# A change to a kernel

A Trainium2 kernel in Tile for eight cores. Each change is traced through the code before it is run; then its result is given, and at the end why.

## The inputs

From the reference program:

~~~python
kernel_name = 'mk_early_fusion_d1_tok_img256_r4_0d6dc0'
~~~

The reference program's inputs, by name, type and shape, before any split over the cores:

~~~text
x: bfloat16 [2, 64, 128, 64]
txt: bfloat16 [2, 128, 64]
L0_tok_W: bfloat16 [64, 1152]
L0_attn_W_qkv: bfloat16 [64, 192]
L0_attn_b_qkv: bfloat16 [192]
L0_attn_W_out: bfloat16 [64, 64]
L0_attn_b_out: bfloat16 [64]
L0_ffn_ln1_w: bfloat16 [64]
L0_ffn_ln2_w: bfloat16 [64]
L0_ffn_wq: bfloat16 [64, 64]
L0_ffn_wk: bfloat16 [32, 64]
L0_ffn_wv: bfloat16 [32, 64]
L0_ffn_wo: bfloat16 [64, 64]
L0_ffn_router_w: bfloat16 [8, 64]
L0_ffn_w1: bfloat16 [8, 170, 64]
L0_ffn_w2: bfloat16 [8, 64, 170]
L0_ffn_w3: bfloat16 [8, 170, 64]
~~~

## The kernel

This version passes the check below. Parts that the changes do not touch are left out, as marked.

~~~python
import numpy as np
import ml_dtypes
from concourse import mybir
import concourse.bass as bass
BF = mybir.dt.bfloat16
F32 = mybir.dt.float32
FR = mybir.dt.float32r
H16 = mybir.dt.float16
I32 = mybir.dt.int32
ET = mybir.EngineType
ALU = mybir.AluOpType
ACTF = mybir.ActivationFunctionType
AX = mybir.AxisListType
GROUPS = [list(range(8))]
NE, HID = 8, 170
ROUNDS = [[0, 2], [1, 3, 7], [4, 5, 6, 8]]
def input_shard_spec():
    return {}
def _width(kb):
    return 144 - 16 * kb
def _tables():
    bf = ml_dtypes.bfloat16
# ... lines 23 to 26 left out
    for a in range(7):
        for h in range(2):
            for p in range(8):
                t = 8 * h + p
                for f in range(9):
                    cb[a * 18 + f, h, p, a] = np.cos(2 * np.pi * f * t / 16) / 4
                    if 0 < f < 8:
                        cb[a * 18 + 9 + f, h, p, a] = -np.sin(2 * np.pi * f * t / 16) / 4
    k = np.cos(np.pi * np.arange(4) / 8)
    fac = 1 + np.arange(20000) / 20000
    v = (fac[:, None] * k / 4).astype(np.float32)
    fac = float(fac[np.argmin(np.abs(v.astype(np.float16).astype(np.float32) / v - 1).max(axis=1))])
    cb *= fac
    cs = cb[:, 1].sum(axis=1)
    t0 = np.concatenate([cb.reshape(128, 112), cs.reshape(128, 7)], axis=1).astype(np.float16)
    zs = np.zeros((128, 64), np.float32)
    for j in range(2):
        zs[32 * j + 16, 32 * j:32 * j + 32] = 1
    sv = np.zeros((128, 16), np.float32)
    for p in range(128):
        if p % 64 >= 48:
            sv[p, p % 64 - 48] = 1
    t1 = np.concatenate([ident, pm, pm, zs, sv], axis=1).astype(bf)
    gs = np.zeros((8, 4, 128), np.float32)
    for j in range(4):
        gs[2 * j + 1, j, 0:64] = 1
        gs[2 * j, j, 64:128] = 1
    t2 = gs.reshape(8, 512).astype(bf)
    k = np.arange(1152)
    kpos = (128 * (k // 128) + 16 * ((k % 16) // 2) + 2 * ((k % 128) // 16) + k % 2).astype(np.float32).reshape(1, 1152)
    pc = np.zeros((8, 128, 120), np.float32)
    inv = 1.0 / 10000.0 ** (np.arange(0, 16, 2, dtype=np.float32) / 16)
    for i in range(8):
        for t in range(3):
# ... lines 61 to 83 left out
PAIRS = [(0, 2), (4, 6), (1, 3), (5, 7)]
def kernel(tc, ins, outs):
    nc = tc.nc
    V, S, T, G, SY = nc.vector, nc.scalar, nc.tensor, nc.gpsimd, nc.sync
# ... lines 88 to 95 left out
    pid_s = SY.partition_id()
    pid_a = S.partition_id()
    pid_g = G.partition_id()
    MAN = {ET.PE, ET.Activation, ET.DVE}
    redo, redo2 = tc.alloc_semaphore("redo"), tc.alloc_semaphore("redo2")
    with tc.sbuf_pool(name="sb", bufs=1) as sb:
        def tile(name, shape, dt=BF):
            return sb.tile(shape, dt, name=name)
        EP5 = tile("EP5", [128, 1], F32)
        EP6 = tile("EP6", [128, 1], F32)
        EP11 = tile("EP11", [128, 1], F32)
        SHIFT = tile("SHIFT", [128, 1], F32)
        EP38 = tile("EP38", [128, 1], F32)
        Wn = tile("Wn", [126, 9, 64])
        Wl = tile("Wl", [18, 64])
        TB0 = tile("TB0", [128, 119], H16)
        TB1 = tile("TB1", [128, 336])
        GS = tile("GS", [8, 512])
        MK = tile("MK", [128, 9, 128], F32)
        PC = tile("PC", [128, 120], F32)
        X = tile("X", [128, 2, 16, 64])
        XL = tile("XL", [128, 2, 64])
        TX = tile("TX", [32, 64])
        Wqkv = tile("Wqkv", [64, 192])
        Wout = tile("Wout", [64, 64])
        BQ = tile("BQ", [128, 192])
        BV = tile("BV", [64, 1])
        BO = tile("BO", [64, 1])
        LN = tile("LN", [128, 2])
        WQ3 = tile("WQ3", [128, 64])
        WO = tile("WO", [64, 64])
        RW = tile("RW", [8, 64])
        WA = tile("WA", [128, 8, 2, 64])
        WB = tile("WB", [64, 8, 2, 64])
        W2 = tile("W2", [64, 8, 192])
        WS = tile("WS", [128, 2, 64])
        HT = tile("HT", [128, 3, 128], F32)
        QC = tile("QC", [64, 2, 32])
        YNC = tile("YNC", [64, 2, 2, 128], H16)
        RK = tile("RK", [128, 3, 2, 4, 16], H16)
        RQ = tile("RQ", [128, 3, 2, 2, 4, 16], H16)
        VA = tile("VA", [128, 2, 9, 96], FR)
        ONE = tile("ONE", [128, 1])
        WOP = tile("WOP", [64, 2, 2, 32])
        OUT = tile("OUT", [128, 128])
        OUTC = tile("OUTC", [16, 128])
        PL1 = tile("PL1", [64, 2, 66])
        IDR = tile("IDR", [128, 128], FR)
        IDH = tile("IDH", [128, 128], H16)
        IDF = tile("IDF", [128, 128], F32)
        IDD = tile("IDD", [128, 64], F32)
        ZS = tile("ZS", [64, 64], FR)
        KQ = tile("KQ", [128, 2], F32)
        RHS1 = tile("RHS1", [128, 320], F32)
        RHS2 = tile("RHS2", [64, 192], F32)
        CVO = tile("CVO", [64, 1], F32)
        BQF = tile("BQF", [128, 192], F32)
        WO2 = tile("WO2", [64, 2, 64])
        RWT = tile("RWT", [64, 8], F32)
        W13 = tile("W13", [128, 8, 192])
        W2A = tile("W2A", [128, 8, 64])
        W2B = tile("W2B", [128, 4, 64])
        with tc.manual_schedule(engines=MAN | {ET.SP}):
            G.memset(EP5[:], 1e-5)
            G.memset(EP6[:], 1e-6)
            G.memset(EP11[:], 1e-11)
            G.memset(SHIFT[:], -4.0)
            G.memset(EP38[:], 1.2e-38)
            W = ins["L0_tok_W"]
            x2 = x.rearrange("b c t v -> c b t v")
            SY.dma_start(out=Wn[:], in_=W[0:63, :].rearrange("(g a) (f c) -> (a f) g c", a=7, f=18))
            SY.dma_start(out=Wl[:], in_=W[63:64, :].rearrange("a (f c) -> (a f) c", f=18))
            S.dma_start(out=TB0[:], in_=t0_d[:, :])
            S.dma_start(out=PC[:], in_=pc_d[bass.ds(pid_a, 1), :, :].rearrange("a p f -> (a p) f"))
            SY.dma_start(out=X[0:64], in_=x2[:, :, bass.ds(pid_s * 16, 16), :])
            S.dma_start(out=X[64:128, :, 0:8, :], in_=x2[:, :, bass.ds(pid_a * 16 + 8, 8), :])
            halo = 16 * ((pid_g + 1) % 8)
            G.dma_start(out=X[64:128, :, 8:16, :], in_=x2[:, :, bass.ds(halo, 8), :])
            S.preload_act_table_set("natural_log_exp_and_others")
            SY.dma_start(out=TB1[:], in_=t1_d[:, :])
            G.dma_start(out=Wqkv[:], in_=ins["L0_attn_W_qkv"][:, :])
            tv = txt.rearrange("b (t i u) c -> b t i u c", i=8, u=2)
            SY.dma_start(out=TX[:], in_=tv[:, :, bass.ds(pid_s, 1), :, :].rearrange("b t i u c -> b t (i u) c"))
            SY.dma_start(out=XL[64:128], in_=x2[:, :, 127, :])
            G.dma_start(out=Wout[:], in_=ins["L0_attn_W_out"][:, :])
            G.dma_start(out=BQ[:], in_=ins["L0_attn_b_qkv"][:].unsqueeze(0).to_broadcast([128, 192]))
# ... lines 182 to 219 left out
            G.tensor_copy(PdF[:], Pd)
            G.memset(W2[:, :, 170:192], 0.0)
            G.dma_start(out=W2[:, :, 0:170], in_=ins["L0_ffn_w2"].rearrange("e c h -> c e h"))
            G.memset(RK[:], 0.0)
            G.memset(RQ[:], 0.0)
            G.memset(KQ[:], 0.0)
            G.memset(WOP[:], 0.0)
            G.tensor_copy(WOP[:, :, :, 0:16], WO[:].rearrange("p (g a d) -> p a g d", a=2, g=2))
            G.tensor_copy(ZS[:], TB1[0:64, 256:320])
            pp_cm = tc.psum_pool(name="p1", bufs=1)
            pp = pp_cm.__enter__()
            def pa(shape, dt=F32, tag="a", bufs=3):
                return pp.tile(shape, dt, tag=tag, bufs=bufs, name=tag)
            WP = pa([128, 8, 64])
            WSP = pa([128, 64])
            for h in range(2):
                for g in range(9):
# ... lines 237 to 241 left out
            WE = tile("WE", [128, 8, 2, 64])
            S.activation(WE[:, :, 0, :], WP[:], ACTF.Copy, scale=unscale)
            V.scalar_tensor_tensor(WE[:, 0:4, 1, :], in0=WP[:, 0:4], scalar=unscale, in1=WE[:, 0:4, 0, :], op0=ALU.mult, op1=ALU.subtract)
            V.scalar_tensor_tensor(WE[:, 4:8, 1, :], in0=WP[:, 4:8], scalar=unscale, in1=WE[:, 4:8, 0, :], op0=ALU.mult, op1=ALU.subtract)
# ... lines 246 to 248 left out
            HP = [pa([128, 128]), pa([128, 128])]
            def tokens(n, p0, p1):
                for p in range(p0, p1):
                    T.matmul(HP[n][:], lhsT=WE[:, p].rearrange("q a o -> q (a o)"), rhs=X[:, :, 8 * n + p, :], start=p == 0, stop=n == 0 and p == 7)
# ... lines 253 to 268 left out
            TXP = pa([64, 32], BF, tag="w", bufs=2)
# ... lines 270 to 285 left out
            PS1 = [pp.tile([128, 320], F32, tag="tri", bufs=3, name="PS1") for t in range(3)]
# ... lines 287 to 298 left out
            lnf = tile("lnf", [128, 2], F32)
# ... lines 300 to 303 left out
            WQT = tile("WQT", [64, 128], F32)
# ... lines 305 to 310 left out
            T.matmul(w_ps5[:], lhsT=PdF[:, 0:64], rhs=WQT[:], start=True, stop=True)
            S.copy(RHS2[:, 0:128], w_ps5[:])
            G.tensor_copy(RHS2[:, 128:192], RHS1[0:64, 256:320])
            for b in range(1):
                wo_ps = pa([64, 2, 64], BF, tag="w", bufs=2)
                for a in range(2):
                    T.transpose(wo_ps[:, a, :], WOP[:, a].rearrange("p g d -> p (g d)"), id64)
                S.copy(WO2[:], wo_ps[:])
            rw_ps = pa([64, 8], BF, tag="w", bufs=2)
            T.transpose(rw_ps[:], RW[:], ident[0:8, 0:8])
            S.activation(RWT[:], rw_ps[:], ACTF.Copy, scale=lnf[0:64, 1:2])
            def expert_weights(e2):
                wp = pa([128, 2, 192], BF, tag="w", bufs=2)
                for k in range(2):
                    e = 2 * e2 + k
                    T.transpose(wp[:, k, 0:128], WA[:, e].rearrange("p a c -> p (a c)"), ident)
                    T.transpose(wp[:, k, 128:192], WB[:, e].rearrange("p a c -> p (a c)"), id64)
                S.activation(W13[:, 2 * e2:2 * e2 + 2, :], wp[:], ACTF.Copy, scale=lnf[:, 1:2])
            expert_weights(0)
            QKV = tile("QKV", [128, 3, 192], H16)
            S2t = tile("S2t", [128, 3, 2, 64])
# ... lines 332 to 336 left out
            rk4 = tile("rk4", [128, 5], F32)
            V.tensor_scalar(rk4[:, 0:3], sums[:, :, 1], 1e-7, None, op0=ALU.add)
            V.reciprocal(rk4[:, 0:3], rk4[:, 0:3])
            V.tensor_tensor(rk4[:, 3:5], rk4[:, 2:3].to_broadcast([128, 2]), PC[:, 114:116], op=ALU.mult)
# ... lines 341 to 347 left out
            BB = tile("BB", [128, 3, 64], F32)
# ... lines 349 to 352 left out
            KV = [KVa, KVb]
# ... lines 354 to 359 left out
            for t in range(2):
                for b in range(2):
                    sl = slice(64 * b, 64 * b + 64)
                    T.matmul(KV[b][:, 64:65], lhsT=K2s[sl, t, :], rhs=ONE[sl], start=False, stop=False, skip_group_check=True)
            for b in range(2):
                T.matmul(KV[b][:, 64:65], lhsT=K2s[0:32, 2 + b, :], rhs=ONE[0:32], start=False, stop=True, skip_group_check=True)
            V.tensor_copy(PL1[:, 0, 0:65], KVa[:, 0:65])
            S.copy(PL1[:, 1, 0:65], KVb[:, 0:65])
            EV1 = tile("EV1", [64, 8, 132])
            with tc.collective(replica_groups=GROUPS, shared_outs=[EV1[:]], sems=1) as cc:
                (s1,) = cc.sems
                n = cc.remote_dma_broadcast_einops(EV1[:], PL1[:].rearrange("p a f -> p (a f)"), remote_sem=s1, repeat="R p f -> S p R f")
                cc.wait_inc(s1, n, acquire=[EV1[:]])
            expert_weights(1)
            H1P = [pa([64, 160]), pa([64, 128])]
            h1 = [H1P[0][:, 0:128], H1P[1][:], H1P[0][:, 128:160]]
            for t in range(3):
                m = 128 if t < 2 else 32
                T.matmul(h1[t], lhsT=IDD[:], rhs=HT[:, t, 0:m], start=t < 2, stop=False, skip_group_check=True)
                T.matmul(h1[t], lhsT=BB[:, t, :], rhs=IDF[:, 0:m], start=False, stop=False, skip_group_check=True)
            for t in range(3):
                V.scalar_tensor_tensor(S2t[:, t, 0, :], in0=QKV[:, t, 0:64], scalar=1.0, in1=QKV[:, t, 0:64], op0=ALU.mult, op1=ALU.mult, accum_out=sums[:, t, 0:1])
            q4s = tile("q4s", [128, 3], F32)
            den = tile("den", [128, 3], F32)
            for t in range(3):
                S.activation(sqj[:], S2t[:, t, 0, :], ACTF.Square, accum_out=q4s[:, t:t + 1])
            V.tensor_scalar(den[:], sums[:, :, 0], 1e-7, 1e-12, op0=ALU.add, op1=ALU.mult)
            S.activation(q4s[:], q4s[:], ACTF.Ln, bias=EP38[:])
            S.activation(q4s[:], q4s[:], ACTF.Exp, scale=0.5)
            V.tensor_tensor(den[:], q4s[:], den[:], op=ALU.max)
            V.reciprocal(den[:], den[:])
            Q2 = tile("Q2", [128, 3, 64])
            V.tensor_tensor(Q2[:], S2t[:, :, 0, :], den[:].unsqueeze(2).to_broadcast([128, 3, 64]), op=ALU.mult)
            QTP = pa([64, 3, 128], BF)
            for t in range(3):
                T.transpose(QTP[:, t, :], Q2[:, t, :], ident)
            Q2T = tile("Q2T", [64, 3, 128])
            S.copy(Q2T[:], QTP[:])
            for b in range(2):
                S.copy(QC[:, b, 16 * b:16 * b + 16], QTP[:, 2, 16 * b:16 * b + 16])
            M2P = pa([64, 2, 64], tag="w", bufs=2)
            for b in range(2):
                for r in range(8):
# ... lines 403 to 422 left out
            PS2 = [pp.tile([128, 192], F32, tag="tri", bufs=3, name="PS2") for t in range(3)]
            for t in range(3):
                T.matmul(PS2[t][:], lhsT=H1T[:, t, :], rhs=RHS2[:], start=True, stop=True)
            var2 = tile("var2", [128, 3], F32)
            r2 = tile("r2", [128, 3], F32)
            sc = tile("sc", [128, 3], F32)
            for t in range(3):
                S.activation(sqj[:], PS2[t][:, 128:192], ACTF.Square, accum_out=var2[:, t:t + 1])
            S.activation(sc[:], var2[:], ACTF.Ln, bias=EP11[:], scale=1.000001)
            S.activation(sc[:], sc[:], ACTF.Exp, scale=-0.5)
            rot = tile("rot", [128, 3, 6, 2, 2, 8], F32)
            ra = tile("ra", [128, 3, 6, 2, 8], F32)
            for t in range(3):
                V.tensor_tensor(rot[:, t].rearrange("p h s u d -> p h s (u d)"), PS2[t][:, 0:96].rearrange("p (h d) -> p h d", h=6).unsqueeze(2).to_broadcast([128, 6, 2, 16]),
                                PC[:, 32 * t:32 * t + 32].rearrange("p (s d) -> p s d", s=2).unsqueeze(1).to_broadcast([128, 6, 2, 16]), op=ALU.mult)
            for h0, h1_ in ((4, 6), (0, 4)):
# ... lines 439 to 452 left out
            KTP = [pa([128, 160], H16), pa([128, 128], H16)]
# ... lines 454 to 457 left out
            PL2 = tile("PL2", [128, 2, 144], H16)
            def by_query(dst, n):
                return dst[:, :, 0:128].rearrange("p b (v n) -> p n b v", n=2)[:, n]
            def by_batch(src):
                return src.rearrange("p (b v) -> p b v", b=2)
            V.tensor_copy(by_query(PL2, 0), by_batch(KTP[0][:, 0:128]))
# ... lines 464 to 474 left out
            V.tensor_copy(RQv[:, :, :, 0, :], qf[:])
            S.copy(RQv[:, :, :, 1, :], qf[:])
            V.tensor_tensor(RQv[:, :, :, 2, :], qf[:], RQv[:, :, :, 0, :], op=ALU.subtract)
            V.tensor_reduce(n2[:, 0:6], kq2[:, 0:6, :], axis=AX.X, op=ALU.add)
            G.tensor_tensor(kq2[:, 6:18, :], qf[:].rearrange("p t h d -> p (t h) d"), qf[:].rearrange("p t h d -> p (t h) d"), op=ALU.mult)
            V.tensor_reduce(KQ[:, 0:1], n2[:, 0:6], axis=AX.X, op=ALU.max)
            QT = tile("QT", [128, 2, 2, 144], H16)
            RQf = RQ[:].rearrange("p t a g u d -> p t a (g u d)")
            QP = [pa([128, 320], H16), pa([128, 256], H16)]
            for a in range(2):
# ... lines 485 to 487 left out
            for a in range(2):
                V.tensor_copy(by_query(QT[:, :, a, :], 0), by_batch(QP[0][:, 128 * a:128 * a + 128]))
                S.copy(by_query(QT[:, :, a, :], 1), by_batch(QP[1][:, 128 * a:128 * a + 128]))
                V.tensor_copy(QT[:, :, a, 128:144], by_batch(QP[0][:, 256 + 32 * a:288 + 32 * a]))
            S.activation(r2[:], var2[:], ACTF.Ln, bias=EP5[:])
            S.activation(r2[:], r2[:], ACTF.Exp, scale=-0.5)
            EVK = tile("EVK", [128, 8], F32)
            with tc.collective(replica_groups=GROUPS, shared_outs=[EVK[:]], sems=1) as cc:
                (s4,) = cc.sems
                n = cc.remote_dma_broadcast_einops(EVK[:].unsqueeze(2), KQ[:, 0:1], remote_sem=s4, repeat="R p f -> S p R f")
                cc.wait_inc(s4, n, acquire=[EVK[:]])
            hc2 = tile("hc2", [128, 3, 64], F32)
            for t in range(3):
                S.copy(hc2[:, t, :], PS2[t][:, 128:192])
            expert_weights(2)
            expert_weights(3)
            gx = tile("gx", [128, 3, 64], F32)
            w2p = pa([128, 8, 64], BF, tag="w", bufs=2)
            for e in range(8):
                T.transpose(w2p[:, e, :], W2[:, e, 0:128], id64)
            S.copy(W2A[:], w2p[:])
            w2q = pa([128, 4, 64], BF, tag="w", bufs=2)
            for j, (ea, eb) in enumerate(PAIRS):
                T.transpose(w2q[0:64, j, :], W2[:, ea, 128:192], id64)
                T.transpose(w2q[64:128, j, :], W2[:, eb, 128:192], id64)
            S.copy(W2B[:], w2q[:])
            pp_cm.__exit__(None, None, None)
            pp_cm = tc.psum_pool(name="p2", bufs=1)
            pp = pp_cm.__enter__()
            G.memset(VA[:, 0].bitcast(F32), 0.0)
            G.memset(VA[:, 1].bitcast(F32), 0.0)
            G.memset(VA[:, :, :, 16:17].bitcast(F32), 1.0)
            G.memset(VA[:, :, :, 80:81].bitcast(F32), 1.0)
            G.memset(YNC[:], 0.0)
            G.dma_start(out=MK[:].rearrange("p k f -> p (k f)"), in_=kp_d[:, :].to_broadcast([128, 1152]))
            KT = tile("KT", [128, 2, 9, 128], H16)
            def kt_copy(eng, b, k0, k1):
                (eng.copy if eng is S else eng.tensor_copy)(
                    KT[:, b, k0:k1, :].rearrange("p k (r u) -> p k r u", u=16),
                    EV2[:, :, 144 * b + 16 * k0:144 * b + 16 * k1].rearrange("p r (k u) -> p k r u", u=16))
            kt_copy(V, 0, 0, 3)
            kt_copy(S, 0, 3, 6)
            kt_copy(V, 0, 6, 9)
            kt_copy(G, 1, 0, 5)
            kt_copy(G, 1, 5, 9)
            YP = [pp.tile([64, 2, 144], F32, name="YP%d" % b) for b in range(2)]
            SP_, PT, OFF = {}, {}, {}
            def scores(b, rd):
                sp = pp.tile([128, 2, 512], F32, name="sp", tag="sp", bufs=2)
                off, offs = 0, []
                for kb in ROUNDS[rd]:
                    w = _width(kb)
                    for g in range(2):
                        T.matmul(sp[:, g, off:off + 2 * w], lhsT=KT[64 * g:64 * g + 64, b, kb, :],
                                 rhs=QT[64 * g:64 * g + 64, b, :, 16 * kb:144], start=True, stop=True)
                    offs.append(off)
                    off += 2 * w
                SP_[b, rd], OFF[b, rd] = sp, (offs, off)
            def probs(b, rd):
                offs, used = OFF[b, rd]
                pt = sb.tile([128, 2, 512], FR, name="pt", tag="pt", bufs=3)
                S.activation(pt[:, :, 0:used], SP_[b, rd][:, :, 0:used], ACTF.Exp, bias=SHIFT[:])
                for kb, o in zip(ROUNDS[rd], offs):
                    blk = pt[:, :, o:o + 2 * _width(kb)].rearrange("p g (a q) -> p g a q", a=2)[:, :, :, 0:16]
                    V.tensor_tensor(blk, blk, PC[:, 98:114].unsqueeze(1).unsqueeze(1).to_broadcast([128, 2, 2, 16]), op=ALU.mult)
                PT[b, rd] = pt
            def values(b):
                vp = [pp.tile([128, 9, 16], F32, name="vp%d" % g, tag="m", bufs=2) for g in range(2)]
                for kb in range(9):
                    for g in range(2):
                        sl = slice(64 * g, 64 * g + 64)
                        T.matmul(vp[g][:, kb, :], lhsT=KT[sl, b, kb, :], rhs=TB1[sl, 320:336], start=True, stop=True)
                for g in range(2):
                    V.tensor_copy(VA[:, b, :, 64 * g:64 * g + 16], vp[g][:])
            def outputs(b, rd):
                for kb, o in zip(ROUNDS[rd], OFF[b, rd][0]):
                    w = _width(kb)
                    for g in (1, 0):
                        T.matmul(YP[b][0:64 if g else 32, :, 16 * kb:144], lhsT=VA[:, b, kb, 32 * g:32 + 64 * g], rhs=PT[b, rd][:, g, o:o + 2 * w],
                                 start=(kb, g) == (0, 1), stop=(kb, g) == (8, 0), skip_group_check=True)
            YN = tile("YN", [64, 2, 2, 144], H16)
            YS = tile("YS", [64, 2, 2, 144], FR)
            ZR = tile("ZR", [64, 2, 2, 144], F32)
            def normalise(b):
                zp = [pp.tile([64, 144], F32, name="zp%d" % a, tag="m", bufs=2) for a in range(2)]
                for a in range(2):
                    V.tensor_copy(YS[:, b, a, :], YP[b][:, a, :])
                    T.matmul(zp[a][:], lhsT=ZS[:], rhs=YS[:, b, a, :], start=True, stop=True)
                    S.activation(ZR[:, b, a, :], zp[a][:], ACTF.Ln)
                for a in range(2):
                    S.activation(ZR[:, b, a, :], ZR[:, b, a, :], ACTF.Exp, scale=-1.0)
                    V.tensor_tensor(YN[:, b, a, :], YS[:, b, a, :], ZR[:, b, a, :], op=ALU.mult)
            KQ2 = tile("KQ2", [128, 2], F32)
            kqm = tile("kqm", [1, 2], F32)
            safe = tile("safe", [1, 1], I32)
# ... lines 583 to 585 left out
            values(0)
            for k in range(6):
                probs(*order[k])
                if k == 0:
                    for t in range(3):
                        V.tensor_scalar(gx[:, t, :], hc2[:, t, :], r2[:, t:t + 1], 8.0, op0=ALU.mult, op1=ALU.mult)
                if k + 2 < 6:
                    scores(*order[k + 2])
                if k == 1:
                    V.tensor_reduce(n2[:, 6:18], kq2[:, 6:18, :], axis=AX.X, op=ALU.add)
                    V.tensor_reduce(KQ2[:, 1:2], n2[:, 6:18], axis=AX.X, op=ALU.max)
                    V.tensor_reduce(KQ2[:, 0:1], EVK[:], axis=AX.X, op=ALU.max)
                if k == 2:
                    values(1)
                    kqt = pp.tile([1, 2, 128], F32, name="kqt", tag="m", bufs=2)
                    for u in range(2):
                        T.matmul(kqt[:, u, :], lhsT=KQ2[:, u:u + 1], rhs=IDF[:], start=True, stop=True)
                    V.tensor_reduce(kqm[:], kqt[:], axis=AX.X, op=ALU.max)
                    V.tensor_tensor(kqm[:, 0:1], kqm[:, 0:1], kqm[:, 1:2], op=ALU.mult)
                    V.tensor_scalar(safe[:], kqm[:, 0:1], SAFE2, None, op0=ALU.is_le)
                if k == 5:
                    normalise(0)
                outputs(*order[k])
                if k == 4:
                    is_safe = nc.values_load(safe[:], min_val=0, max_val=1)
            s8 = pp.tile([128, 2, 512], F32, name="s8", tag="sp", bufs=2)
            s8v = s8[:].rearrange("p a (k f) -> p (a k) f", f=128)
            s1_ = pp.tile([128, 288], F32, name="s1_", tag="m", bufs=2)
            MKC = tile("MKC", [16, 9, 128], F32)
            junk = tile("junk", [128, 8, 128], F32)
            RM = [tile("RM0", [128, 2, 4, 2], F32), tile("RMC", [16, 2, 4, 2], F32)]
            NM = [tile("NM0", [128, 2, 4], F32), tile("NMC", [16, 2, 4], F32)]
            NMT = tile("NMT", [4, 2, 144], F32)
            NB = tile("NB", [128, 2, 2, 2, 144], F32)
            ptr = tile("ptr", [128, 2, 512], FR)
            count = [0]
            def do(eng, method, *args, wait=True, **kw):
                if count[0] and wait:
                    eng.wait_ge(redo, count[0])
                getattr(eng, method)(*args, **kw).then_inc(redo, 1)
                count[0] += 1
            count2 = [0]
            def do2(eng, method, *args, wait=True, **kw):
                if count2[0] and wait:
                    eng.wait_ge(redo2, count2[0])
                getattr(eng, method)(*args, **kw).then_inc(redo2, 1)
                count2[0] += 1
            with tc.If(is_safe < 1):
                with tc.tile_critical(name="rowmax"):
# ... lines 635 to 637 left out
                    for b in range(2):
                        for g in range(2):
                            sl = slice(64 * g, 64 * g + 64)
                            for a in range(2):
                                for u, (q0, m, mk) in enumerate(((0, 128, MK), (128, 16, MKC))):
                                    for h in range(2):
                                        do(T, "matmul", s8[0:m, h, :], lhsT=QT[sl, b, a, q0:q0 + m], rhs=KT[sl, b, 4 * h:4 * h + 4, :], start=True, stop=True, wait=h == 0)
                                    do(T, "matmul", s1_[0:m, 0:128], lhsT=QT[sl, b, a, q0:q0 + m], rhs=KT[sl, b, 8, :], start=True, stop=True, wait=False)
                                    do(V, "tensor_tensor_reduce", junk[0:m], s8v[0:m], mk[0:m, 0:8, :], 1.0, -3.0e38, ALU.add, ALU.max, RM[u][:, a, 2 * b + g, 0:1])
                                    do(V, "tensor_tensor_reduce", junk[0:m, 0, :], s1_[0:m, 0:128], mk[0:m, 8, :], 1.0, -3.0e38, ALU.add, ALU.max, RM[u][:, a, 2 * b + g, 1:2])
# ... lines 648 to 657 left out
            with tc.If(is_safe < 1):
                with tc.tile_critical(name="redo"):
                    for b, rd in order:
                        offs, used = OFF[b, rd]
                        for k, (kb, o) in enumerate(zip(ROUNDS[rd], offs)):
                            w = _width(kb)
                            for g in range(2):
                                do2(T, "matmul", s8[:, g, o:o + 2 * w], lhsT=KT[64 * g:64 * g + 64, b, kb, :],
                                    rhs=QT[64 * g:64 * g + 64, b, :, 16 * kb:144], start=True, stop=True, wait=k == 0 and g == 0)
                        for kb, o in zip(ROUNDS[rd], offs):
                            sv = s8[:, :, o:o + 2 * _width(kb)].rearrange("p g (a q) -> p g a q", a=2)
# ... lines 669 to 674 left out
                        for k, (kb, o) in enumerate(zip(ROUNDS[rd], offs)):
                            w = _width(kb)
                            for g in (1, 0):
                                do2(T, "matmul", YP[b][0:64 if g else 32, :, 16 * kb:144], lhsT=VA[:, b, kb, 32 * g:32 + 64 * g], rhs=ptr[:, g, o:o + 2 * w],
                                    start=(kb, g) == (0, 1), stop=(kb, g) == (8, 0), skip_group_check=True, wait=k == 0 and g == 1)
                    s2v = s1_[0:64, :].rearrange("p (a q) -> p a q", a=2)
                    do2(V, "tensor_copy", YS[:, 0], YP[0][:])
                    do2(T, "matmul", s2v, lhsT=ZS[:], rhs=YS[:, 0], start=True, stop=True)
                    do2(S, "activation", ZR[:, 0], s2v, ACTF.Ln)
                    do2(S, "activation", ZR[:, 0], ZR[:, 0], ACTF.Exp, scale=-1.0)
                    do2(V, "tensor_tensor", YN[:, 0], YS[:, 0], ZR[:, 0], op=ALU.mult)
            normalise(1)
            for b in range(2):
                V.tensor_copy(YNC[:, b, :, 16 * b:16 * b + 16], YN[:, b, :, 128:144])
            op_ = pp.tile([128, 3, 64], F32, name="op_", tag="m", bufs=2)
            for n in range(2):
                for b in range(2):
                    for a in range(2):
                        T.matmul(op_[64 * b:64 * b + 64, n, :], lhsT=YN[:, b, a, n:128:2], rhs=WO2[:, a, :], start=a == 0, stop=a == 1, skip_group_check=True)
            for b in range(2):
                for a in range(2):
                    T.matmul(op_[:, 2, :], lhsT=YNC[:, b, a, :], rhs=WO2[:, a, :], start=(a, b) == (0, 0), stop=(a, b) == (1, 1), skip_group_check=True)
            xr = tile("xr", [128, 3, 64], F32)
            V.tensor_tensor(xr[:], op_[:], gx[:], op=ALU.add)
            pp_cm.__exit__(None, None, None)
            pp_cm = tc.psum_pool(name="p3", bufs=1)
# ... lines 701 to 711 left out
            acc = pp.tile([128, 4, 64], F32, name="acc")
# ... lines 713 to 716 left out
            ftp = [pp.tile([64, 160], F32, name="ftp0", tag="a", bufs=3), pp.tile([64, 128], F32, name="ftp1", tag="a", bufs=3)]
# ... lines 718 to 723 left out
            FTR = tile("FTR", [64, 3, 128], F32)
# ... lines 725 to 734 left out
            LP = pp.tile([128, 3, 8], F32, name="LP", tag="a", bufs=3)
# ... lines 736 to 740 left out
            E = tile("E", [128, 3, 8], F32)
            EM = tile("EM", [128, 3, 8], F32)
# ... lines 743 to 754 left out
            GF = tile("GF", [128, 4, 288])
            WGT = tile("WGT", [8, 288])
            def parts_of(c):
                kind, idx = chunks[c]
                return [(idx, 0, 128)] if kind == "A" else [(PAIRS[idx][0], 0, 64), (PAIRS[idx][1], 64, 64)]
            SIL, HPS = {}, {}
            def up(c):
                hp = pp.tile([128, 2, 512], F32, name="hp", tag="hp", bufs=2)
                for u in range(2):
                    lo = 0 if chunks[c + u][0] == "A" else 128
                    for e, q0, m in parts_of(c + u):
                        bb = 0 if e % 2 == 0 else 64
                        T.matmul(hp[q0:q0 + m, u, 0:288], lhsT=W13[bb:bb + 64, e, lo:lo + m], rhs=FT2[bb:bb + 64, :], start=True, stop=True)
                sil = sb.tile([128, 2, 288], BF, name="sil", tag="sil", bufs=3)
                S.activation(sil[:], hp[:, :, 0:288], ACTF.Silu)
                SIL[c], SIL[c + 1] = sil[:, 0, :], sil[:, 1, :]
            def gate(j):
                gp = pp.tile([128, 288], F32, name="gp", tag="a", bufs=3)
                T.matmul(gp[:], lhsT=GS[:, 128 * j:128 * j + 128], rhs=WGT[:], start=True, stop=True)
                V.tensor_tensor(GF[:, j, :], FT2[:], gp[:], op=ALU.mult)
            H3, HH = {}, {}
            def lin(c):
                h3s = [pp.tile([128, 288], F32, name="h3", tag="a", bufs=3) for u in range(2)]
# ... lines 778 to 786 left out
                for u in range(2):
                    hh = sb.tile([128, 288], BF, name="hh", tag="hh", bufs=4)
                    V.tensor_tensor(hh[:], SIL[c + u], h3s[u][:], op=ALU.mult)
                    HH[c + u] = hh
            def down(c):
                kind, idx = chunks[c]
                w2 = W2A[:, idx, :] if kind == "A" else W2B[:, idx, :]
                hh = HH[c]
                for t in range(2):
                    T.matmul(acc[:, t, :], lhsT=hh[:, 128 * t:128 * t + 128], rhs=w2, start=False, stop=c == 11, skip_group_check=True)
                for u in range(2):
                    T.matmul(acc[0:16, 2 + u, :], lhsT=hh[:, 256 + u:288:2], rhs=w2, start=False, stop=c == 11, skip_group_check=True)
            up(0)
            up(2)
            wgp = pp.tile([8, 288], BF, name="wgp", tag="a", bufs=3)
# ... lines 802 to 822 left out
            EVC = tile("EVC", [16, 8, 128])
# ... lines 824 to 834 left out
~~~

## The check

Each version is built for the chip and then run in the instruction-level simulator with its race detector on. The run must end, and the outputs must be finite and agree with the reference within bounds. A version can fail by a data race, a semaphore race, a deadlock, NaN or inf, wrong values, a read of memory that it has not written, or a refusal by the build. The simulator fills memory that was never written with NaN and refuses most reads of bytes that still belong to an earlier tile. Tile gives a tile its slot at its first write; tiles of one tag take their slots in the order in which the code first writes them, while other ready work may be reordered; a deadlock over slots is found when the kernel is built.

## Change 1, to the kernel above

~~~diff
--- before.py
+++ after.py
@@ -42,10 +42,10 @@
     zs = np.zeros((128, 64), np.float32)
     for j in range(2):
         zs[32 * j + 16, 32 * j:32 * j + 32] = 1
-    sv = np.zeros((128, 16), np.float32)
+    sv = np.zeros((128, 32), np.float32)
     for p in range(128):
         if p % 64 >= 48:
-            sv[p, p % 64 - 48] = 1
+            sv[p, 16 * (p // 64) + p % 64 - 48] = 1
     t1 = np.concatenate([ident, pm, pm, zs, sv], axis=1).astype(bf)
     gs = np.zeros((8, 4, 128), np.float32)
     for j in range(4):
@@ -104,12 +104,14 @@
         EP5 = tile("EP5", [128, 1], F32)
         EP6 = tile("EP6", [128, 1], F32)
         EP11 = tile("EP11", [128, 1], F32)
+        LN8 = tile("LN8", [128, 1], F32)
         SHIFT = tile("SHIFT", [128, 1], F32)
         EP38 = tile("EP38", [128, 1], F32)
+        FZ = tile("FZ", [128, 512])
         Wn = tile("Wn", [126, 9, 64])
         Wl = tile("Wl", [18, 64])
         TB0 = tile("TB0", [128, 119], H16)
-        TB1 = tile("TB1", [128, 336])
+        TB1 = tile("TB1", [128, 352])
         GS = tile("GS", [8, 512])
         MK = tile("MK", [128, 9, 128], F32)
         PC = tile("PC", [128, 120], F32)
@@ -156,22 +158,24 @@
         W2A = tile("W2A", [128, 8, 64])
         W2B = tile("W2B", [128, 4, 64])
         with tc.manual_schedule(engines=MAN | {ET.SP}):
+            V.memset(FZ[:], 0.0)
             G.memset(EP5[:], 1e-5)
             G.memset(EP6[:], 1e-6)
             G.memset(EP11[:], 1e-11)
             G.memset(SHIFT[:], -4.0)
+            G.memset(LN8[:], float(np.log(8.0)))
             G.memset(EP38[:], 1.2e-38)
             W = ins["L0_tok_W"]
             x2 = x.rearrange("b c t v -> c b t v")
             SY.dma_start(out=Wn[:], in_=W[0:63, :].rearrange("(g a) (f c) -> (a f) g c", a=7, f=18))
             SY.dma_start(out=Wl[:], in_=W[63:64, :].rearrange("a (f c) -> (a f) c", f=18))
             S.dma_start(out=TB0[:], in_=t0_d[:, :])
+            S.preload_act_table_set("natural_log_exp_and_others")
             S.dma_start(out=PC[:], in_=pc_d[bass.ds(pid_a, 1), :, :].rearrange("a p f -> (a p) f"))
             SY.dma_start(out=X[0:64], in_=x2[:, :, bass.ds(pid_s * 16, 16), :])
-            S.dma_start(out=X[64:128, :, 0:8, :], in_=x2[:, :, bass.ds(pid_a * 16 + 8, 8), :])
+            SY.dma_start(out=X[64:128, :, 0:8, :], in_=x2[:, :, bass.ds(pid_s * 16 + 8, 8), :])
             halo = 16 * ((pid_g + 1) % 8)
             G.dma_start(out=X[64:128, :, 8:16, :], in_=x2[:, :, bass.ds(halo, 8), :])
-            S.preload_act_table_set("natural_log_exp_and_others")
             SY.dma_start(out=TB1[:], in_=t1_d[:, :])
             G.dma_start(out=Wqkv[:], in_=ins["L0_attn_W_qkv"][:, :])
             tv = txt.rearrange("b (t i u) c -> b t i u c", i=8, u=2)
@@ -228,8 +232,13 @@
             G.tensor_copy(ZS[:], TB1[0:64, 256:320])
             pp_cm = tc.psum_pool(name="p1", bufs=1)
             pp = pp_cm.__enter__()
-            def pa(shape, dt=F32, tag="a", bufs=3):
+            def pa(shape, dt=F32, tag="a", bufs=2):
                 return pp.tile(shape, dt, tag=tag, bufs=bufs, name=tag)
+            wtile = [pp.tile([128, 512], F32, tag="warm", bufs=1, name="warm")]
+            def warm(*cols):
+                for n in cols:
+                    T.matmul(wtile[0][:, 0:n], lhsT=FZ[:, 0:128], rhs=FZ[:, 0:n], start=True, stop=True, skip_group_check=True)
+            warm(512, 512, 512)
             WP = pa([128, 8, 64])
             WSP = pa([128, 64])
             for h in range(2):
@@ -319,13 +328,16 @@
             rw_ps = pa([64, 8], BF, tag="w", bufs=2)
             T.transpose(rw_ps[:], RW[:], ident[0:8, 0:8])
             S.activation(RWT[:], rw_ps[:], ACTF.Copy, scale=lnf[0:64, 1:2])
-            def expert_weights(e2):
+            def expert_weights(e2, eng=None):
                 wp = pa([128, 2, 192], BF, tag="w", bufs=2)
                 for k in range(2):
                     e = 2 * e2 + k
                     T.transpose(wp[:, k, 0:128], WA[:, e].rearrange("p a c -> p (a c)"), ident)
                     T.transpose(wp[:, k, 128:192], WB[:, e].rearrange("p a c -> p (a c)"), id64)
-                S.activation(W13[:, 2 * e2:2 * e2 + 2, :], wp[:], ACTF.Copy, scale=lnf[:, 1:2])
+                if eng is V:
+                    V.tensor_scalar(W13[:, 2 * e2:2 * e2 + 2, :], wp[:], lnf[:, 1:2], None, op0=ALU.mult)
+                else:
+                    S.activation(W13[:, 2 * e2:2 * e2 + 2, :], wp[:], ACTF.Copy, scale=lnf[:, 1:2])
             expert_weights(0)
             QKV = tile("QKV", [128, 3, 192], H16)
             S2t = tile("S2t", [128, 3, 2, 64])
@@ -370,7 +382,6 @@
                 (s1,) = cc.sems
                 n = cc.remote_dma_broadcast_einops(EV1[:], PL1[:].rearrange("p a f -> p (a f)"), remote_sem=s1, repeat="R p f -> S p R f")
                 cc.wait_inc(s1, n, acquire=[EV1[:]])
-            expert_weights(1)
             H1P = [pa([64, 160]), pa([64, 128])]
             h1 = [H1P[0][:, 0:128], H1P[1][:], H1P[0][:, 128:160]]
             for t in range(3):
@@ -379,6 +390,9 @@
                 T.matmul(h1[t], lhsT=BB[:, t, :], rhs=IDF[:, 0:m], start=False, stop=False, skip_group_check=True)
             for t in range(3):
                 V.scalar_tensor_tensor(S2t[:, t, 0, :], in0=QKV[:, t, 0:64], scalar=1.0, in1=QKV[:, t, 0:64], op0=ALU.mult, op1=ALU.mult, accum_out=sums[:, t, 0:1])
+            expert_weights(1, V)
+            expert_weights(2, V)
+            expert_weights(3, V)
             q4s = tile("q4s", [128, 3], F32)
             den = tile("den", [128, 3], F32)
             for t in range(3):
@@ -390,7 +404,7 @@
             V.reciprocal(den[:], den[:])
             Q2 = tile("Q2", [128, 3, 64])
             V.tensor_tensor(Q2[:], S2t[:, :, 0, :], den[:].unsqueeze(2).to_broadcast([128, 3, 64]), op=ALU.mult)
-            QTP = pa([64, 3, 128], BF)
+            QTP = pa([64, 3, 128], BF, tag="w")
             for t in range(3):
                 T.transpose(QTP[:, t, :], Q2[:, t, :], ident)
             Q2T = tile("Q2T", [64, 3, 128])
@@ -430,6 +444,9 @@
                 S.activation(sqj[:], PS2[t][:, 128:192], ACTF.Square, accum_out=var2[:, t:t + 1])
             S.activation(sc[:], var2[:], ACTF.Ln, bias=EP11[:], scale=1.000001)
             S.activation(sc[:], sc[:], ACTF.Exp, scale=-0.5)
+            S.activation(r2[:], var2[:], ACTF.Ln, bias=EP5[:])
+            S.activation(r2[:], r2[:], ACTF.Exp, scale=-0.5, bias=LN8[:])
+            gx = tile("gx", [128, 3, 64], F32)
             rot = tile("rot", [128, 3, 6, 2, 2, 8], F32)
             ra = tile("ra", [128, 3, 6, 2, 8], F32)
             for t in range(3):
@@ -478,6 +495,15 @@
             V.tensor_reduce(n2[:, 0:6], kq2[:, 0:6, :], axis=AX.X, op=ALU.add)
             G.tensor_tensor(kq2[:, 6:18, :], qf[:].rearrange("p t h d -> p (t h) d"), qf[:].rearrange("p t h d -> p (t h) d"), op=ALU.mult)
             V.tensor_reduce(KQ[:, 0:1], n2[:, 0:6], axis=AX.X, op=ALU.max)
+            w2p = pa([128, 8, 64], BF, tag="w", bufs=2)
+            for e in range(8):
+                T.transpose(w2p[:, e, :], W2[:, e, 0:128], id64)
+            S.copy(W2A[:], w2p[:])
+            w2q = pa([128, 4, 64], BF, tag="w", bufs=2)
+            for j, (ea, eb) in enumerate(PAIRS):
+                T.transpose(w2q[0:64, j, :], W2[:, ea, 128:192], id64)
+                T.transpose(w2q[64:128, j, :], W2[:, eb, 128:192], id64)
+            S.copy(W2B[:], w2q[:])
             QT = tile("QT", [128, 2, 2, 144], H16)
             RQf = RQ[:].rearrange("p t a g u d -> p t a (g u d)")
             QP = [pa([128, 320], H16), pa([128, 256], H16)]
@@ -489,28 +515,13 @@
                 V.tensor_copy(by_query(QT[:, :, a, :], 0), by_batch(QP[0][:, 128 * a:128 * a + 128]))
                 S.copy(by_query(QT[:, :, a, :], 1), by_batch(QP[1][:, 128 * a:128 * a + 128]))
                 V.tensor_copy(QT[:, :, a, 128:144], by_batch(QP[0][:, 256 + 32 * a:288 + 32 * a]))
-            S.activation(r2[:], var2[:], ACTF.Ln, bias=EP5[:])
-            S.activation(r2[:], r2[:], ACTF.Exp, scale=-0.5)
             EVK = tile("EVK", [128, 8], F32)
             with tc.collective(replica_groups=GROUPS, shared_outs=[EVK[:]], sems=1) as cc:
                 (s4,) = cc.sems
                 n = cc.remote_dma_broadcast_einops(EVK[:].unsqueeze(2), KQ[:, 0:1], remote_sem=s4, repeat="R p f -> S p R f")
                 cc.wait_inc(s4, n, acquire=[EVK[:]])
-            hc2 = tile("hc2", [128, 3, 64], F32)
-            for t in range(3):
-                S.copy(hc2[:, t, :], PS2[t][:, 128:192])
-            expert_weights(2)
-            expert_weights(3)
-            gx = tile("gx", [128, 3, 64], F32)
-            w2p = pa([128, 8, 64], BF, tag="w", bufs=2)
-            for e in range(8):
-                T.transpose(w2p[:, e, :], W2[:, e, 0:128], id64)
-            S.copy(W2A[:], w2p[:])
-            w2q = pa([128, 4, 64], BF, tag="w", bufs=2)
-            for j, (ea, eb) in enumerate(PAIRS):
-                T.transpose(w2q[0:64, j, :], W2[:, ea, 128:192], id64)
-                T.transpose(w2q[64:128, j, :], W2[:, eb, 128:192], id64)
-            S.copy(W2B[:], w2q[:])
+            for t in range(3):
+                S.activation(gx[:, t, :], PS2[t][:, 128:192], ACTF.Copy, scale=r2[:, t:t + 1])
             pp_cm.__exit__(None, None, None)
             pp_cm = tc.psum_pool(name="p2", bufs=1)
             pp = pp_cm.__enter__()
@@ -530,6 +541,7 @@
             kt_copy(V, 0, 6, 9)
             kt_copy(G, 1, 0, 5)
             kt_copy(G, 1, 5, 9)
+            wtile[0] = pp.tile([128, 512], F32, tag="warm", bufs=1, name="warm")
             YP = [pp.tile([64, 2, 144], F32, name="YP%d" % b) for b in range(2)]
             SP_, PT, OFF = {}, {}, {}
             def scores(b, rd):
@@ -552,13 +564,10 @@
                     V.tensor_tensor(blk, blk, PC[:, 98:114].unsqueeze(1).unsqueeze(1).to_broadcast([128, 2, 2, 16]), op=ALU.mult)
                 PT[b, rd] = pt
             def values(b):
-                vp = [pp.tile([128, 9, 16], F32, name="vp%d" % g, tag="m", bufs=2) for g in range(2)]
+                vp = pp.tile([128, 9, 32], F32, name="vp", tag="m", bufs=1)
                 for kb in range(9):
-                    for g in range(2):
-                        sl = slice(64 * g, 64 * g + 64)
-                        T.matmul(vp[g][:, kb, :], lhsT=KT[sl, b, kb, :], rhs=TB1[sl, 320:336], start=True, stop=True)
-                for g in range(2):
-                    V.tensor_copy(VA[:, b, :, 64 * g:64 * g + 16], vp[g][:])
+                    T.matmul(vp[:, kb, :], lhsT=KT[:, b, kb, :], rhs=TB1[:, 320:352], start=True, stop=True)
+                V.tensor_copy(VA[:, b].rearrange("p k (g c) -> p k g c", c=16)[:, :, 0::4, :], vp[:].rearrange("p k (g c) -> p k g c", g=2))
             def outputs(b, rd):
                 for kb, o in zip(ROUNDS[rd], OFF[b, rd][0]):
                     w = _width(kb)
@@ -569,11 +578,12 @@
             YS = tile("YS", [64, 2, 2, 144], FR)
             ZR = tile("ZR", [64, 2, 2, 144], F32)
             def normalise(b):
-                zp = [pp.tile([64, 144], F32, name="zp%d" % a, tag="m", bufs=2) for a in range(2)]
+                zpt = pp.tile([64, 2, 144], F32, name="zp", tag="m", bufs=1)
+                zp = [zpt[:, a, :] for a in range(2)]
                 for a in range(2):
                     V.tensor_copy(YS[:, b, a, :], YP[b][:, a, :])
-                    T.matmul(zp[a][:], lhsT=ZS[:], rhs=YS[:, b, a, :], start=True, stop=True)
-                    S.activation(ZR[:, b, a, :], zp[a][:], ACTF.Ln)
+                    T.matmul(zp[a], lhsT=ZS[:], rhs=YS[:, b, a, :], start=True, stop=True)
+                    S.activation(ZR[:, b, a, :], zp[a], ACTF.Ln)
                 for a in range(2):
                     S.activation(ZR[:, b, a, :], ZR[:, b, a, :], ACTF.Exp, scale=-1.0)
                     V.tensor_tensor(YN[:, b, a, :], YS[:, b, a, :], ZR[:, b, a, :], op=ALU.mult)
@@ -586,31 +596,30 @@
             values(0)
             for k in range(6):
                 probs(*order[k])
-                if k == 0:
-                    for t in range(3):
-                        V.tensor_scalar(gx[:, t, :], hc2[:, t, :], r2[:, t:t + 1], 8.0, op0=ALU.mult, op1=ALU.mult)
                 if k + 2 < 6:
                     scores(*order[k + 2])
                 if k == 1:
                     V.tensor_reduce(n2[:, 6:18], kq2[:, 6:18, :], axis=AX.X, op=ALU.add)
                     V.tensor_reduce(KQ2[:, 1:2], n2[:, 6:18], axis=AX.X, op=ALU.max)
                     V.tensor_reduce(KQ2[:, 0:1], EVK[:], axis=AX.X, op=ALU.max)
-                if k == 2:
+                if k == 1:
                     values(1)
-                    kqt = pp.tile([1, 2, 128], F32, name="kqt", tag="m", bufs=2)
-                    for u in range(2):
-                        T.matmul(kqt[:, u, :], lhsT=KQ2[:, u:u + 1], rhs=IDF[:], start=True, stop=True)
+                if k == 3:
                     V.tensor_reduce(kqm[:], kqt[:], axis=AX.X, op=ALU.max)
                     V.tensor_tensor(kqm[:, 0:1], kqm[:, 0:1], kqm[:, 1:2], op=ALU.mult)
                     V.tensor_scalar(safe[:], kqm[:, 0:1], SAFE2, None, op0=ALU.is_le)
                 if k == 5:
                     normalise(0)
                 outputs(*order[k])
+                if k == 2:
+                    kqt = pp.tile([1, 2, 128], F32, name="kqt", tag="m", bufs=1)
+                    for u in range(2):
+                        T.matmul(kqt[:, u, :], lhsT=KQ2[:, u:u + 1], rhs=IDF[:], start=True, stop=True)
                 if k == 4:
                     is_safe = nc.values_load(safe[:], min_val=0, max_val=1)
             s8 = pp.tile([128, 2, 512], F32, name="s8", tag="sp", bufs=2)
             s8v = s8[:].rearrange("p a (k f) -> p (a k) f", f=128)
-            s1_ = pp.tile([128, 288], F32, name="s1_", tag="m", bufs=2)
+            s1_ = pp.tile([128, 288], F32, name="s1_", tag="m", bufs=1)
             MKC = tile("MKC", [16, 9, 128], F32)
             junk = tile("junk", [128, 8, 128], F32)
             RM = [tile("RM0", [128, 2, 4, 2], F32), tile("RMC", [16, 2, 4, 2], F32)]
@@ -686,7 +695,7 @@
             normalise(1)
             for b in range(2):
                 V.tensor_copy(YNC[:, b, :, 16 * b:16 * b + 16], YN[:, b, :, 128:144])
-            op_ = pp.tile([128, 3, 64], F32, name="op_", tag="m", bufs=2)
+            op_ = pp.tile([128, 3, 64], F32, name="op_", tag="m", bufs=1)
             for n in range(2):
                 for b in range(2):
                     for a in range(2):
~~~

### Trace

1. The hunks in order.
- `sv` grows to [128, 32] with a block diagonal.
- New SBUF tiles `LN8` and `FZ` appear, and `TB1` goes to 352 columns.
- `V.memset(FZ)` and `G.memset(LN8)` are added, the table preload moves, and the second X load moves from queue S to SY.
- `pa` default bufs goes from 3 to 2, and a `warm` bank with three matmuls is added.
- `expert_weights` gets a V path, and calls 1 to 3 are regrouped.
- `QTP` moves from tag "a" to tag "w".
- `r2` is computed earlier with bias ln 8, `hc2` goes, and `gx` is written by S.
- `w2p` and `w2q` move ahead of `QP`.
- Pool p2 gets a `warm` tile, and tag "m" drops to bufs 1.
- `values` and `normalise` use one bank each, and `kqt`, `values(1)` and the `kqm` chain move.

2. Selector widths. `TB1[:, 256:320]` stays `zs`, so columns 0 to 319 total 320 and `sv` adds 32, giving 352. The array `t1` widens with it. The declaration of `t1_d` is left out and is not guessed at. For p = 48, `sv[48, 0] = 1`; for p = 112, the column is 16 + 48 - 48 = 16; for p = 127 it is 31. All lie inside 32.

3. New `values`. `lhsT=KT[:, b, kb, :]` has K = 128 and M = 128, and `rhs=TB1[:, 320:352]` is 128 by 32. Output column 16g + c receives exactly row 64g + 48 + c of KT, which is what the two old half matmuls gave. The extra rows are multiplied by zero; could they be NaN? `kt_copy` writes all 128 partitions of KT for both batches and k 0..9, so they are data. The destination view has 96/16 = 6 groups, and `0::4` picks groups 0 and 4, that is columns 0-15 and 64-79, equal to the old `64 * g`. The source view is [128, 9, 2, 16], a matching shape. The tile takes 9*32*4 = 1152 bytes, under one bank. Nine `start=True` matmuls clear bits in that bank, but each writes its own columns and nothing accumulates, which the Trainium skill's PSUM page allows.

4. PSUM of p1. Tags are a 2, w 2, tri 3, warm 1, which is 8 banks. The old layout was 3 + 2 + 3 = 8. The `warm` output [128, 512] F32 is 2048 bytes, exactly one bank; `FZ` is wholly written by `V.memset` first on the V queue, and lhsT and rhs are both bf16.

5. Can two "a" slots deadlock? `WP` and `WSP` take both. `HP[0]` waits for the readers of `WP`, the `WE` instructions printed before it; the reader of `WSP` lies in left-out lines. `H1P` holds two slots for a long stretch; the printed third tile in that stretch was `QTP`, now on "w". `KTP` is a pair whose printed reader precedes `QP`, also a pair. Other uses of "a" inside left-out lines are not visible, so this remains a residual risk rather than a finding.

6. Tag "w" in the new order: wp1, wp2, wp3, `QTP`, `M2P`, then w2p, w2q. wp3 needs wp1 released by V's `tensor_scalar`. V reaches it after the three `S2t` instructions, which need only QKV, so T is not waited on in a circle. `QTP` needs `Q2` from V, later on V than the W13 writes. `M2P` needs the slot of wp3, freed by V. w2p takes the slot of `QTP`, read by the S copies `Q2T` and `QC`. No cycle shows in the printed order.

7. The V path: `V.tensor_scalar(W13..., wp[:], lnf[:, 1:2], None, op0=ALU.mult)` has one PSUM tensor input, bf16, and an F32 [128, 1] scalar in SBUF. Reads of PSUM may be of any dtype, and the output is in SBUF. It is legal, and all W13 slices 0..7 are still written: pairs 0, 1, 2, 3.

8. `gx`. Previously it was hc2 * r2 * 8 with r2 = exp(-0.5 ln(var+eps)). Now r2 = exp(-0.5 ln(...) + ln 8) = 8/sqrt. `LN8` is written by G at the start. `gx = PS2 * r2` on S, through a Copy with pointer scale as W13 already had. Is `PS2` still alive? Its three banks are tag "tri" and no later "tri" tile is printed in p1; the read stands before `pp_cm.__exit__`. `gx` is consumed only at `xr` in the printed lines.

9. The moved w2 transposes read `W2`, written by the G memset and the DMA listed much earlier, so tracked dependencies cover them. S then does `W2A` and `W2B` copies before its QT copy. `QP` transposes wait behind w2q on T, and S has already issued `S.copy(RQv...)`. No loop arises.

10. PSUM of p2: warm 1, YP 2, sp 2 by 4096 bytes = 4 banks, m 1, total 8. The p2 `warm` tile is never written in the printed lines and the diff adds no call. It never asks for a slot, so no NaN can be read through it.

11. Tag "m" with one slot, by first write: vp(0), vp(1), kqt, zp(0), s1_, zp(1), op_. k=0: nothing. k=1: vp(1) waits for V's copy of vp(0), which stands before `probs`. k=2: `outputs`, then kqt matmuls, which wait for V's copy of vp(1) from k=1. `KQ2` was written at k=1. k=3: V reads kqt; the name exists because k=2 ended. k=4: `values_load(safe)` follows the k=3 write. k=5: zp(0) waits for that V read. T at k=3 also issues `scores(*order[5])`, which waits only on S `probs`; V's reduce does not hold S back in a circle.

12. `zpt` halves share one bank: a=0 is read by S while T writes a=1? Tile orders same-bank pairs of engines within a tensor, so the second matmul waits for the first Ln. The `start` clears bits, not the finished data. Bytes: 2*144*4 = 1152.

13. `s1_` waits for zp(0)'s Ln reads, and zp(1) waits until the second If is done with `s1_`. The old two-slot code had the same need, because zp(1) took both slots. op_ then follows the last Ln. That closes without a cycle.

14. X load: `pid_s * 16 + 8` is the same offset on another queue, disjoint partitions 64:128 and rows 0:8. SBUF growth is about 1 KiB less hc2, which is small.

15. Weighing. No certain fault is found. The riskiest new access is the single "m" slot passing through kqt, closed by V's `tensor_reduce(kqm[:], kqt[:]...)` at k == 3 before `normalise(0)` at k == 5. The remaining doubt is a build deadlock from tag "a" use in left-out lines. The forecast is a pass.

Verdict before the run: it passes the check (chance of passing: 80 in 100).

### Result

The version passed the check.

## Why change 1 passed

A near version deadlocked:

~~~text
concourse.bass_interp.DeadlockException: Deadlock detected!
Tile a_449 (needed by I-450, InstMatmult from kernel.py::409) is waiting for a slot of tag 'a' (without tag= or offset=, a tile's tag is its name) of pool 'p1' (bufs=2); all of that tag's slots are held by a_408, a_409.
If the tiles on a line above must be live at the same time, raise bufs= for their tag or give some of them another tag.
Core 0, ins I-451, InstMatmult from kernel.py::409 deadlocked waiting for instruction I-450, InstMatmult from kernel.py::409 to start in instruction I-451
[cut]
~~~

From that version to this one:

~~~diff
--- before.py
+++ after.py
@@ -43,8 +43,8 @@
     for j in range(2):
         zs[32 * j + 16, 32 * j:32 * j + 32] = 1
-    sv = np.zeros((128, 16), np.float32)
+    sv = np.zeros((128, 32), np.float32)
     for p in range(128):
         if p % 64 >= 48:
-            sv[p, p % 64 - 48] = 1
+            sv[p, 16 * (p // 64) + p % 64 - 48] = 1
     t1 = np.concatenate([ident, pm, pm, zs, sv], axis=1).astype(bf)
     gs = np.zeros((8, 4, 128), np.float32)
@@ -112,5 +112,5 @@
         Wl = tile("Wl", [18, 64])
         TB0 = tile("TB0", [128, 119], H16)
-        TB1 = tile("TB1", [128, 336])
+        TB1 = tile("TB1", [128, 352])
         GS = tile("GS", [8, 512])
         MK = tile("MK", [128, 9, 128], F32)
@@ -405,5 +405,5 @@
             Q2 = tile("Q2", [128, 3, 64])
             V.tensor_tensor(Q2[:], S2t[:, :, 0, :], den[:].unsqueeze(2).to_broadcast([128, 3, 64]), op=ALU.mult)
-            QTP = pa([64, 3, 128], BF)
+            QTP = pa([64, 3, 128], BF, tag="w")
             for t in range(3):
                 T.transpose(QTP[:, t, :], Q2[:, t, :], ident)
@@ -565,10 +565,8 @@
                 PT[b, rd] = pt
             def values(b):
-                vp = pp.tile([128, 2, 9, 16], F32, name="vp", tag="m", bufs=1)
+                vp = pp.tile([128, 9, 32], F32, name="vp", tag="m", bufs=1)
                 for kb in range(9):
-                    for g in range(2):
-                        sl = slice(64 * g, 64 * g + 64)
-                        T.matmul(vp[:, g, kb, :], lhsT=KT[sl, b, kb, :], rhs=TB1[sl, 320:336], start=True, stop=True)
-                V.tensor_copy(VA[:, b].rearrange("p k (g c) -> p g k c", c=16)[:, 0::4], vp[:])
+                    T.matmul(vp[:, kb, :], lhsT=KT[:, b, kb, :], rhs=TB1[:, 320:352], start=True, stop=True)
+                V.tensor_copy(VA[:, b].rearrange("p k (g c) -> p k g c", c=16)[:, :, 0::4, :], vp[:].rearrange("p k (g c) -> p k g c", g=2))
             def outputs(b, rd):
                 for kb, o in zip(ROUNDS[rd], OFF[b, rd][0]):
~~~

The change cuts tag "a" of pool p1 from three slots to two, and the easiest break is the stretch where `H1P = [pa([64, 160]), pa([64, 128])]` holds both. Every printed matmul into `h1[t]` has `stop=False`, so those sums are still open when `QTP` is first written. The lines that close and read them are left out, before `H1T` serves as an operand.

In the passing kernel bufs was 3, so `QTP` took the third slot. Here `QTP = pa([64, 3, 128], BF, tag="w")` asks "w" instead. Its two slots turn over there: V's `tensor_scalar` into `W13` reads each `wp` and stands on V before the write of `Q2`, which the transposes need.

The near version kept `QTP` on "a". Its message says a_449, needed by a matmul instruction, waits for tag 'a' (bufs=2) while a_408 and a_409 hold the slots. The source line it cites is `T.transpose(QTP[:, t, :], Q2[:, t, :], ident)`. The holders are the `H1P` pair: the message does not name it, but tiles of one tag are first written in code order, and no other "a" tile stands between `H1P` and `QTP`. The `QTP` transposes stand on the tensor queue ahead of the left-out work that would free `H1P`, so no slot could come free.

The deciding rule comes from the message: a tag needs at least as many slots as it has tiles that must be live at the same time. The near build gave no program, so nothing reached a chip.

The trace in hindsight. Step 5 decided it: "`H1P` holds two slots for a long stretch; the printed third tile in that stretch was `QTP`, now on "w"". That is the pair the near version tripped over, and step 6 followed `QTP` through "w". Recounted: p1 has 2 + 2 + 3 + 1 = 8 banks, p2 has 1 + 2 + 4 + 1 = 8, and `vp` takes 9 * 32 * 4 = 1152 bytes. 

Steps 2 and 5 left open the declaration of `t1_d`, the reader of `WSP` and unseen uses of "a"; the pass settles these for the simulator. Step 15 ranks the single "m" slot as riskiest; the near version's failure was on "a".

To carry over. When a change lowers bufs of a PSUM tag, find the stretch where tiles of that tag hold open accumulations (`stop=False`) and check that every other tile first written there has a slot left or moves to a tag whose slots are freed by instructions already issued.
